# A change to a kernel

A Trainium2 kernel in raw Bass. Each change is traced through the code before it is run; then its result is given, and at the end why.

## The inputs

From the reference program:

~~~python
kernel_name = 'mk_conv_seq_d2_conv_nchw256_r2_9fb0ec'
_drawn_inputs = setup_inputs
def setup_inputs(seed: int=0):
    np.random.seed(seed)
    _w = jnp.asarray
    def _rec_inputs():
        import jax
        import jax.numpy as jnp
        _gk = jax.random.key(seed)
        x = 7.22e-05 + 1 * jax.random.normal(jax.random.fold_in(_gk, 1), (8, 128, 32, 32), jnp.float32)
        return x
    x = _rec_inputs()
    def _L0_conv_setup():
        import jax, jax.numpy as jnp
        import numpy as np
        C = 128
        C_BAR = C // 8
        key = jax.random.key(seed)
        ks = jax.random.split(key, 8)
        B, H, W = (8, 32, 32)
        s = lambda fan_in: 1.0 / np.sqrt(fan_in)
        x = jax.random.normal(ks[0], (B, C, H, W), dtype=jnp.float32)
        Wf = jax.random.normal(ks[1], (C_BAR, C), dtype=jnp.float32) * s(C)
        bf = jax.random.normal(ks[2], (C_BAR,), dtype=jnp.float32) * 0.01
        Wg = jax.random.normal(ks[3], (C_BAR, C), dtype=jnp.float32) * s(C)
        bg = jax.random.normal(ks[4], (C_BAR,), dtype=jnp.float32) * 0.01
        Wh = jax.random.normal(ks[5], (C, C), dtype=jnp.float32) * s(C)
        bh = jax.random.normal(ks[6], (C,), dtype=jnp.float32) * 0.01
        gamma = jnp.full((1,), 0.5, dtype=jnp.float32)
        return {'x': x, 'Wf': Wf, 'bf': bf, 'Wg': Wg, 'bg': bg, 'Wh': Wh, 'bh': bh, 'gamma': gamma}
    _L0_conv_all = _L0_conv_setup()
    _L0_conv_in = {k: v for k, v in _L0_conv_all.items() if k in ('Wf', 'bf', 'Wg', 'bg', 'Wh', 'bh', 'gamma')}
    del _L0_conv_all
    def _L1_conv_setup():
        import jax, jax.numpy as jnp
        import numpy as np
        NUM_GROUPS = 32
        NUM_FEATURES = 128
        EPS = 1e-05
        key = jax.random.key(seed)
        x = jax.random.normal(key, (32, NUM_FEATURES, 32, 32), dtype=jnp.float32)
        gamma = jnp.ones((NUM_FEATURES,), jnp.float32)
        beta = jnp.zeros((NUM_FEATURES,), jnp.float32)
        return {'x': x, 'gamma': gamma, 'beta': beta}
    _L1_conv_all = _L1_conv_setup()
    _L1_conv_in = {k: v for k, v in _L1_conv_all.items() if k in ('gamma', 'beta')}
    del _L1_conv_all
    return {'x': x, 'L0_conv_Wf': _L0_conv_in['Wf'], 'L0_conv_bf': _L0_conv_in['bf'], 'L0_conv_Wg': _L0_conv_in['Wg'], 'L0_conv_bg': _L0_conv_in['bg'], 'L0_conv_Wh': _L0_conv_in['Wh'], 'L0_conv_bh': _L0_conv_in['bh'], 'L0_conv_gamma': _L0_conv_in['gamma'], 'L1_conv_gamma': _L1_conv_in['gamma'], 'L1_conv_beta': _L1_conv_in['beta']}
def setup_inputs(seed=0):
    import zlib
    import numpy as np
    out = dict(_drawn_inputs(seed))
    spreads = {'L1_conv_gamma': (1.0, 0.2), 'L1_conv_beta': (0.0, 0.1)}
    factors = {'L0_conv_bf': 5.102, 'L0_conv_bg': 8.0, 'L0_conv_bh': 3.777}
    for name, (base, spread) in spreads.items():
        noise = np.random.default_rng([zlib.crc32(name.encode()), seed]).standard_normal(out[name].shape)
        drawn = base * np.exp(spread * noise) if base else spread * noise
        out[name] = jnp.asarray(drawn.astype(out[name].dtype))
    for name, factor in factors.items():
        out[name] = (out[name] * factor).astype(out[name].dtype)
    return out
~~~

## The kernel

This version passes the check below. Lines that stand in the diff are not repeated here, as marked.

~~~python
from contextlib import ExitStack
import numpy as np
import concourse.bass as bass
# ... lines 4 to 9 stand in the diff
AX_X = mybir.AxisListType.X
P = 128
BANK = 512
E_SLOTS = 4
# ... lines 14 to 22 stand in the diff
    KP = 4 * 16
    assert C == P and B % 2 == 0 and T % E_SLOTS == 0
    with ExitStack() as ctx:
        def sb(name, shape, dt=F32):
            return ctx.enter_context(nc.sbuf_tensor(name, shape, dt))
        def ps(name, shape):
            return ctx.enter_context(nc.psum_tensor(name, shape, F32))
        def sem(name):
            return ctx.enter_context(nc.semaphore(name))
        x_all = sb("x_all", [P, B, N])
# ... lines 33 to 39 stand in the diff
        g_parts = [sb(f"g_parts{i}", [P, N], F32R) for i in range(2)]
        values = [sb(f"values{i}", [P, T, P]) for i in range(2)]
        probs = [sb(f"probs{i}", [P, N]) for i in range(E_SLOTS)]
        vnorm = [sb(f"vnorm{i}", [P, P]) for i in range(E_SLOTS)]
        nmax = sb("nmax", [P, T])
# ... lines 45 to 52 stand in the diff
        mhalf = sb("mhalf", [P, B])
        cos = sb("cos", [P, P])
        nabs = sb("nabs", [P, P])
        top = sb("top", [P, 8])
        top_at = sb("top_at", [P, 8], U32)
        top_f = sb("top_f", [P, 8])
        member = [sb(f"member{i}", [P, P]) for i in range(PARTNERS)]
        memberT = sb("memberT", [P, P])
        mom = sb("mom", [P, 2 * B])
        msq = sb("msq", [P, B])
        var = sb("var", [P, B])
        inv = sb("inv", [P, B])
        scl = sb("scl", [P, B])
        msc = sb("msc", [P, B])
        shf = sb("shf", [P, B])
# ... lines 68 to 77 stand in the diff
        fg_ready = sem("fg_ready")
        v_proj = sem("v_proj")
        v_ready = sem("v_ready")
        scores = sem("scores")
        max_ready = sem("max_ready")
        exp_done = sem("exp_done")
        rinv_ready = sem("rinv_ready")
# ... lines 85 to 97 stand in the diff
        memberT_ready = sem("memberT_ready")
        mom_made = sem("mom_made")
        var_ready = sem("var_ready")
        inv_ready = sem("inv_ready")
        shift_ready = sem("shift_ready")
        v_out = sem("v_out")
        a_out = sem("a_out")
# ... lines 105 to 144 stand in the diff
                nc.gpsimd.tensor_tensor(rnorm[:, b:b + 1], nsq[:, b:b + 1], mhalf[:, 0:1],
                                        ALU.pow).then_inc(rnorm_ready, 1)
            pool.wait_ge(var_ready, 1)
# ... lines 148 to 159 stand in the diff
                    act.wait_ge(probs_used, g + 1 - E_SLOTS)
# ... lines 161 to 204 stand in the diff
                act.wait_ge(a_out, n + 1)
                act.dma_start(out[b], y_all[:, b, :]).then_inc(stored, 16)
        @block.vector
        def _(dve):
            def row_max(g, t):
                dve.wait_ge(scores, g + 1)
                nc.vector.reduce_max(nmax[:, t % T:t % T + 1], s_ps[t % 2][:, :], AX_X,
                                     negate=True).then_inc(max_ready, 1)
            def normalise_values(g, t, par, fresh=False):
                dve.wait_ge(exp_done, g + 1)
                nc.vector.reciprocal(rinv[:, t:t + 1], rsum[:, t:t + 1]).then_inc(rinv_ready, 1)
                dve.wait_ge(rinv_ready, g + 1)
                if not fresh:
# ... lines 218 to 296 stand in the diff
            step(nc.vector.tensor_copy(top_f[:, :], top_at[:, :]))
            for k in range(PARTNERS):
                step(nc.vector.scalar_tensor_tensor(member[k][:, :], wd[:, IOTA:IOTA + P], top_f[:, k + 1:k + 2],
                                                    ident if k == 0 else member[k - 1][:, :],
                                                    ALU.is_equal, ALU.add))
            dve.wait_ge(member_T, 1)
            nc.vector.tensor_copy(memberT[:, :], w_ps[:, 0:P]).then_inc(memberT_ready, 1)
            dve.wait_ge(mom_made, 1)
            step(nc.vector.tensor_scalar(mom[:, :], o_ps[:, 0:2 * B], 1.0 / ((PARTNERS + 1) * N), None, ALU.mult))
            step(nc.vector.tensor_tensor(msq[:, :], mom[:, 0:B], mom[:, 0:B], ALU.mult))
# ... lines 307 to 333 stand in the diff
                for h in halves:
                    last = nc.tensor.matmul(s_ps[t % 2][:, h], f_parts[par][:, t * P:(t + 1) * P],
                                            g_parts[par][:, h], start=True, stop=True)
                last.then_inc(scores, 1)
            def attend(g, t):
                pe.wait_ge(vn_ready, g + 1)
                for h in halves:
# ... lines 341 to 406 stand in the diff
def kernel(x, L0_conv_Wf, L0_conv_bf, L0_conv_Wg, L0_conv_bg, L0_conv_Wh, L0_conv_bh, L0_conv_gamma,
           L1_conv_gamma, L1_conv_beta):
    import concourse.bacc as bacc
    from concourse.bass_utils import run_bass_kernel_spmd
    f32 = np.float32
    a = {k: np.asarray(v) for k, v in locals().items() if k.startswith(("x", "L"))}
    B, C, Hh, Ww = a["x"].shape
    CB = a["L0_conv_Wf"].shape[0]
    wide = np.zeros((P, WIDE), f32)
    wide[:, WFG:WFG + P] = np.concatenate([a["L0_conv_Wf"].T] * 4 + [a["L0_conv_Wg"].T] * 4, axis=1)
    wide[:, WHT:WHT + P] = a["L0_conv_Wh"].T
# ... lines 418 to 431 stand in the diff
    build(nc, *args)
    r = run_bass_kernel_spmd(nc, [arrays], core_ids=[0])
    return r.results[0]["out_dram"].reshape(B, C, Hh, Ww)
~~~

## The check

Each version is built for the chip and then run in the instruction-level simulator with its race detector on. The run must end, and the outputs must be finite and agree with the reference within bounds. A version can fail by a data race, a semaphore race, a deadlock, NaN or inf, wrong values, a read of memory that it has not written, or a refusal by the build. The simulator fills memory that was never written with NaN and refuses most reads of bytes that still belong to an earlier tile.

## Change 1, to the kernel above

~~~diff
--- before.py
+++ after.py
@@ -4,6 +4,7 @@
 from concourse import mybir
 F32 = mybir.dt.float32
 F32R = mybir.dt.float32r
+BF16 = mybir.dt.bfloat16
 U32 = mybir.dt.uint32
 ALU = mybir.AluOpType
 ACT = mybir.ActivationFunctionType
@@ -14,9 +15,10 @@
 PARTNERS = 3
 NORM_FLOOR = 1e-12
 GN_EPS = 1e-5
-WFG, WHT, BH, IDENT, IOTA, WIDE = 0, 128, 256, 384, 512, 640
-C_BFG, C_NMASK, C_GAMMA, C_GNG, C_GNB, COLS = 0, 1, 2, 3, 4, 5
-def build(nc, x, wide, cols, out):
+WARM_UPS = 8
+WFG, BFG, NMASK, GAMMA, GNG, GNB, WHT = 0, 128, 129, 130, 131, 132, 133
+BH, IDENT, IOTA, WIDE = WHT + 128, WHT + 256, WHT + 384, WHT + 512
+def build(nc, x, wide, out):
     B, C, N = x.shape
     T = N // P
     H = N // BANK
@@ -33,7 +35,7 @@
         y_all = sb("y_all", [P, B, N])
         x_cur = sb("x_cur", [P, N])
         wd = sb("wd", [P, WIDE])
-        cl = sb("cl", [P, COLS])
+        warm = sb("warm", [P, BANK], BF16)
         fg32 = sb("fg32", [P, N])
         fg_neg = sb("fg_neg", [P, N], F32R)
         f_parts = [sb(f"f_parts{i}", [P, N], F32R) for i in range(2)]
@@ -45,8 +47,10 @@
         rsum = sb("rsum", [P, T])
         rinv = sb("rinv", [P, T])
         squares = sb("squares", [P, N])
-        y_n = sb("y_n", [P, N])
-        y_nT = sb("y_nT", [P, T, P])
+        y_cur = sb("y_cur", [P, N])
+        yT = sb("yT", [P, T, P])
+        gram_rows = sb("gram_rows", [P, P])
+        last_halves = sb("last_halves", [P, 2, H])
         stats = sb("stats", [P, 2 * B])
         nsq = sb("nsq", [P, B])
         rnorm = sb("rnorm", [P, B])
@@ -68,10 +72,14 @@
         s_ps = [ps(f"s_ps{i}", [P, N]) for i in range(2)]
         o_ps = ps("o_ps", [P, N])
         w_ps = ps("w_ps", [P, N])
+        head_in = [sem("head_in0"), sem("head_in1")]
         x_in = [sem("x_in0"), sem("x_in1")]
+        wfg_in = sem("wfg_in")
         const_in = sem("const_in")
         cur_in = sem("cur_in")
-        set_up = sem("set_up")
+        warm_set = sem("warm_set")
+        halves_set = sem("halves_set")
+        zeros_set = sem("zeros_set")
         fg_proj = sem("fg_proj")
         fg_copied = sem("fg_copied")
         neg_ready = sem("neg_ready")
@@ -85,13 +93,16 @@
         vn_ready = sem("vn_ready")
         probs_used = sem("probs_used")
         y_ready = sem("y_ready")
+        y_kept = sem("y_kept")
         sq_ready = sem("sq_ready")
+        sums_ready = sem("sums_ready")
         nsq_ready = sem("nsq_ready")
         rnorm_ready = sem("rnorm_ready")
-        yn_ready = sem("yn_ready")
         yT_made = sem("yT_made")
         yT_ready = sem("yT_ready")
         gram_made = sem("gram_made")
+        gram_scaled = sem("gram_scaled")
+        gram_turned = sem("gram_turned")
         gram_added = sem("gram_added")
         tail = sem("tail")
         member_T = sem("member_T")
@@ -105,40 +116,52 @@
         stored = sem("stored")
         ident = wd[:, IDENT:IDENT + P]
         halves = [slice(h * BANK, (h + 1) * BANK) for h in range(H)]
+        TH = T // H
+        L = B - 1
         ACT_IMAGES = [b for b in range(B) if b % 3 == 2]
         VEC_IMAGES = [b for b in range(B) if b % 3 != 2]
+        def image(stack, b):
+            return stack[:, bass.ds(b, 1), :].rearrange("p a n -> p (a n)")
+        def run_stages(engine, stage):
+            stage(0, 0, first=True, previous=False, turn=False)
+            stage(1, 1, turn=False)
+            with engine.Fori(0, B // 2 - 2) as i:
+                stage(2 * i + 2, 0, x_count=16 * i + 32)
+                stage(2 * i + 3, 1, x_count=16 * i + 32)
+            stage(B - 2, 0, load_ahead=False, x_count=8 * B)
+            stage(B - 1, 1, project=False)
         block = ctx.enter_context(nc.Block())
         @block.sync
         def _(sp):
             def load(b, par):
                 sp.dma_start(x_all[:, b, :], x[b]).then_inc(x_in[par], 16)
-            def stage(b, par, load_ahead=True, first=False):
-                sp.wait_ge(v_proj, b + 1)
-                sp.wait_ge(x_in[1 - par], 16 * ((b + 1 - (1 - par)) // 2 + 1) if first else 8 * (b + 1 - (1 - par)) + 16)
-                sp.dma_start(x_cur[:, :], x_all[:, b + 1, :]).then_inc(cur_in, 16)
-                if load_ahead:
-                    load(b + 2, par)
-            sp.dma_start(x_cur[:, :], x[0]).then_inc(cur_in, 16)
-            sp.dma_start(cl[:, :], cols).then_inc(const_in, 16)
-            load(0, 0)
+            def stage(b, par, first=False, previous=True, turn=True, project=True, load_ahead=True, x_count=16):
+                if project:
+                    sp.wait_ge(v_proj, b + 1)
+                    sp.wait_ge(x_in[1 - par], x_count)
+                    sp.dma_start(x_cur[:, :], x_all[:, b + 1, :]).then_inc(cur_in, 16)
+                    if load_ahead:
+                        load(b + 2, par)
+                if previous:
+                    sp.wait_ge(y_ready, b)
+                    sp.dma_start(y_all[:, b - 1, :], y_cur[:, :]).then_inc(y_kept, 16)
+            for h in range(H):
+                sp.dma_start(x_all[:, 0, halves[h]], x[0][:, halves[h]]).then_inc(head_in[h], 16)
             load(1, 1)
-            sp.wait_ge(x_in[0], 16)
-            stage(0, 0, first=True)
-            with sp.Fori(0, B // 2 - 2) as i:
-                for k in range(2):
-                    stage(2 * i + 1 + k, 1 - k)
-            stage(B - 3, 1)
-            stage(B - 2, 0, load_ahead=False)
+            run_stages(sp, stage)
             for n, b in enumerate(VEC_IMAGES):
                 sp.wait_ge(v_out, n + 1)
                 sp.dma_start(out[b], y_all[:, b, :]).then_inc(stored, 16)
             sp.wait_ge(stored, 16 * B)
         @block.gpsimd
         def _(pool):
-            nc.gpsimd.memset(mhalf[:, :], -0.5).then_inc(set_up, 1)
-            pool.wait_ge(set_up, 5)
+            nc.gpsimd.memset(mhalf[:, :], -0.5).then_inc(halves_set, 1)
+            pool.wait_ge(halves_set, 1)
             for b in range(B):
-                pool.wait_ge(sq_ready, b + 1)
+                if b < L:
+                    pool.wait_ge(sq_ready, b + 1)
+                else:
+                    pool.wait_ge(sums_ready, 1)
                 nc.gpsimd.tensor_scalar(nsq[:, b:b + 1], stats[:, b + B:b + B + 1], NORM_FLOOR ** 2, None,
                                         ALU.max).then_inc(nsq_ready, 1)
                 pool.wait_ge(nsq_ready, b + 1)
@@ -148,12 +171,11 @@
             nc.gpsimd.tensor_tensor(inv[:, :], var[:, :], mhalf[:, :], ALU.pow).then_inc(inv_ready, 1)
         @block.scalar
         def _(act):
-            act.dma_start(wd[:, :], wide).then_inc(const_in, 16)
-            def copy_fg(b):
-                act.wait_ge(fg_proj, b + 1)
-                act.wait_ge(fg_ready, 2 * b)
-                nc.scalar.activation(fg32[:, :], w_ps[:, :], ACT.Identity,
-                                     bias=cl[:, C_BFG:C_BFG + 1]).then_inc(fg_copied, 1)
+            act.dma_start(wd[:, 0:WHT], wide[:, 0:WHT]).then_inc(wfg_in, 16)
+            act.dma_start(wd[:, WHT:WIDE], wide[:, WHT:WIDE]).then_inc(const_in, 16)
+            def copy_fg(columns):
+                nc.scalar.activation(fg32[:, columns], w_ps[:, columns], ACT.Identity,
+                                     bias=wd[:, BFG:BFG + 1]).then_inc(fg_copied, 1)
             def exp(g, t, fresh=False):
                 act.wait_ge(max_ready, g + 1)
                 if not fresh:
@@ -161,44 +183,41 @@
                 nc.scalar.activation(probs[t % E_SLOTS][:, :], s_ps[t % 2][:, :], ACT.Exp,
                                      bias=nmax[:, t % T:t % T + 1],
                                      accum_out=rsum[:, t % T:t % T + 1]).then_inc(exp_done, 1)
-            def square(b):
-                act.wait_ge(y_ready, b + 1)
-                nc.scalar.activation(squares[:, :], y_all[:, bass.ds(b, 1), :].rearrange("p a n -> p (a n)"),
-                                     ACT.Square, accum_out=stats[:, bass.ds(b + B, 1)]).then_inc(sq_ready, 1)
-            def normalise(b):
-                act.wait_ge(rnorm_ready, b + 1)
-                nc.scalar.activation(y_n[:, :], y_all[:, bass.ds(b, 1), :].rearrange("p a n -> p (a n)"),
-                                     ACT.Copy, scale=rnorm[:, bass.ds(b, 1)]).then_inc(yn_ready, 1)
-            def copy_yT(b):
-                act.wait_ge(yT_made, b + 1)
-                act.wait_ge(gram_added, b + 1)
-                nc.scalar.activation(y_nT[:, :, :].rearrange("p t c -> p (t c)"), w_ps[:, :],
-                                     ACT.Copy).then_inc(yT_ready, 1)
-            def stage(b, project=True, previous=True, first=False):
+            def stage(b, par, first=False, previous=True, turn=True, project=True, load_ahead=True, x_count=16):
                 for t in range(T):
                     if project or t + 2 < T:
                         exp(b * T + t + 2, t + 2, fresh=first and t + 2 < E_SLOTS)
                     if t == 0 and previous:
-                        square(b - 1)
+                        act.wait_ge(y_ready, b)
+                        nc.scalar.activation(squares[:, :], y_cur[:, :], ACT.Square,
+                                             accum_out=stats[:, bass.ds(b - 1 + B, 1)]).then_inc(sq_ready, 1)
                     if t == 1 and project:
-                        copy_fg(b + 1)
-                    if t == 1 and previous:
-                        normalise(b - 1)
+                        act.wait_ge(fg_proj, b + 1 + H)
+                        act.wait_ge(fg_ready, 2 * b + H + 2)
+                        copy_fg(slice(0, N))
                     if t == 3 and previous:
-                        copy_yT(b - 1)
-            act.wait_ge(const_in, 32)
-            copy_fg(0)
+                        act.wait_ge(yT_made, b)
+                        nc.scalar.activation(yT[:, :, :].rearrange("p t c -> p (t c)"), w_ps[:, :],
+                                             ACT.Copy).then_inc(yT_ready, 1)
+            act.wait_ge(wfg_in, 16)
+            for h in range(H):
+                act.wait_ge(fg_proj, h + 1)
+                copy_fg(halves[h])
             exp(0, 0, fresh=True)
             exp(1, 1, fresh=True)
-            stage(0, previous=False, first=True)
-            with act.Fori(0, B // 2 - 1) as i:
-                for k in range(2):
-                    stage(2 * i + 1 + k)
-            stage(B - 1, project=False)
-            square(B - 1)
-            normalise(B - 1)
-            copy_yT(B - 1)
+            run_stages(act, stage)
+            act.wait_ge(y_ready, L + 1)
+            nc.scalar.activation(squares[:, halves[0]], y_all[:, L, halves[0]], ACT.Square,
+                                 accum_out=last_halves[:, 1, 0:1]).then_inc(sq_ready, 1)
+            act.wait_ge(yT_made, L + 1)
+            act.wait_ge(gram_made, L)
+            nc.scalar.activation(yT[:, 0:TH, :].rearrange("p t c -> p (t c)"), s_ps[0][:, halves[0]],
+                                 ACT.Copy).then_inc(yT_ready, 1)
+            act.wait_ge(y_ready, L + 2)
+            nc.scalar.activation(squares[:, halves[1]], y_all[:, L, halves[1]], ACT.Square,
+                                 accum_out=last_halves[:, 1, 1:2]).then_inc(sq_ready, 1)
             act.wait_ge(shift_ready, 1)
+            act.wait_ge(y_kept, 16 * L)
             for n, b in enumerate(ACT_IMAGES):
                 nc.scalar.activation(y_all[:, b, :], y_all[:, b, :], ACT.Identity, bias=shf[:, b:b + 1],
                                      scale=scl[:, b:b + 1]).then_inc(a_out, 1)
@@ -218,79 +237,96 @@
                     dve.wait_ge(probs_used, g + 1 - E_SLOTS)
                 nc.vector.tensor_scalar(vnorm[t % E_SLOTS][:, :], values[par][:, t, :], rinv[:, t:t + 1], None,
                                         ALU.mult).then_inc(vn_ready, 1)
-            def split_fg(b, par):
-                dve.wait_ge(fg_copied, b + 1)
-                nc.vector.tensor_scalar(fg_neg[:, :], fg32[:, :], cl[:, C_NMASK:C_NMASK + 1], None,
+            def high_parts(columns):
+                nc.vector.tensor_scalar(fg_neg[:, columns], fg32[:, columns], wd[:, NMASK:NMASK + 1], None,
                                         ALU.mult).then_inc(neg_ready, 1)
-            def parts_g(b, par):
-                dve.wait_ge(neg_ready, b + 1)
-                nc.vector.tensor_tensor(g_parts[par][0:KP, :], fg32[KP:P, :], fg_neg[KP:P, :].bitcast(F32),
+            def parts(to, rows, columns):
+                nc.vector.tensor_tensor(to[0:KP, columns], fg32[rows, columns], fg_neg[rows, columns].bitcast(F32),
                                         ALU.add).then_inc(fg_ready, 1)
-            def parts_f(b, par):
-                nc.vector.tensor_tensor(f_parts[par][0:KP, :], fg32[0:KP, :], fg_neg[0:KP, :].bitcast(F32),
-                                        ALU.add).then_inc(fg_ready, 1)
+            f_rows, g_rows = slice(0, KP), slice(KP, P)
             def add_value_bias(b, par):
                 dve.wait_ge(v_proj, b + 1)
                 bias = wd[:, BH:BH + P].rearrange("p (a c) -> p a c", a=1).to_broadcast([P, T, P])
                 nc.vector.tensor_tensor(values[par][:, :, :], w_ps[:, :].rearrange("p (t c) -> p t c", c=P),
                                         bias, ALU.add).then_inc(v_ready, 1)
-            def residual(b):
+            def residual(b, first):
                 dve.wait_ge(probs_used, T * (b + 1))
-                nc.vector.scalar_tensor_tensor(y_all[:, bass.ds(b, 1), :].rearrange("p a n -> p (a n)"), o_ps[:, :],
-                                               cl[:, C_GAMMA:C_GAMMA + 1],
-                                               x_all[:, bass.ds(b, 1), :].rearrange("p a n -> p (a n)"),
+                if not first:
+                    dve.wait_ge(y_kept, 16 * b)
+                    dve.wait_ge(sq_ready, b)
+                    dve.wait_ge(yT_made, b)
+                nc.vector.scalar_tensor_tensor(y_cur[:, :], o_ps[:, :], wd[:, GAMMA:GAMMA + 1], image(x_all, b),
                                                ALU.mult, ALU.add,
                                                accum_out=stats[:, bass.ds(b, 1)]).then_inc(y_ready, 1)
-            def add_gram(b):
+            def scale_gram(b, product):
                 dve.wait_ge(gram_made, b + 1)
+                dve.wait_ge(rnorm_ready, b + 1)
+                nc.vector.tensor_scalar(gram_rows[:, :], product, rnorm[:, bass.ds(b, 1)], 1.0 / B,
+                                        ALU.mult, ALU.mult).then_inc(gram_scaled, 1)
+            def add_gram(b, turned):
+                dve.wait_ge(gram_turned, b + 1)
                 dve.wait_ge(gram_added, b + 1)
-                nc.vector.tensor_tensor(cos[:, :], w_ps[:, 0:P], cos[:, :], ALU.add).then_inc(gram_added, 1)
-            def stage(b, par, project=True, previous=True, first=False, gram=True):
+                nc.vector.scalar_tensor_tensor(cos[:, :], turned, rnorm[:, bass.ds(b, 1)], cos[:, :],
+                                               ALU.mult, ALU.add).then_inc(gram_added, 1)
+            def stage(b, par, first=False, previous=True, turn=True, project=True, load_ahead=True, x_count=16):
                 for t in range(T):
                     normalise_values(b * T + t, t, par, fresh=first and t < E_SLOTS)
                     if t == 0 and previous:
-                        residual(b - 1)
+                        residual(b - 1, first=not turn)
+                    if t == 0 and turn:
+                        scale_gram(b - 2, w_ps[:, 0:P])
                     if project or t + 2 < T:
                         row_max(b * T + t + 2, t + 2)
-                    if t == 1 and gram:
-                        add_gram(b - 2)
+                    if t == 1 and turn:
+                        add_gram(b - 2, w_ps[:, BANK:BANK + P])
                     if project:
                         if t == 2:
-                            split_fg(b + 1, 1 - par)
-                            parts_g(b + 1, 1 - par)
+                            dve.wait_ge(fg_copied, b + 1 + H)
+                            high_parts(slice(0, N))
+                            dve.wait_ge(neg_ready, b + 1 + H)
+                            parts(g_parts[1 - par], g_rows, slice(0, N))
                         if t == 3:
-                            parts_f(b + 1, 1 - par)
+                            parts(f_parts[1 - par], f_rows, slice(0, N))
                         if t == 6:
                             add_value_bias(b + 1, 1 - par)
+            nc.vector.memset(warm[:, :], 0.0).then_inc(warm_set, 1)
             for i in range(2):
-                nc.vector.memset(f_parts[i][KP:P, :].bitcast(F32), 0.0).then_inc(set_up, 1)
-                nc.vector.memset(g_parts[i][KP:P, :].bitcast(F32), 0.0).then_inc(set_up, 1)
+                nc.vector.memset(f_parts[i][KP:P, :].bitcast(F32), 0.0).then_inc(zeros_set, 1)
+                nc.vector.memset(g_parts[i][KP:P, :].bitcast(F32), 0.0).then_inc(zeros_set, 1)
             nc.vector.memset(cos[:, :], 0.0).then_inc(gram_added, 1)
-            dve.wait_ge(set_up, 5)
-            dve.wait_ge(const_in, 32)
-            split_fg(0, 0)
-            parts_g(0, 0)
-            parts_f(0, 0)
-            add_value_bias(0, 0)
+            dve.wait_ge(wfg_in, 16)
+            for h in range(H):
+                dve.wait_ge(fg_copied, h + 1)
+                high_parts(halves[h])
+                dve.wait_ge(neg_ready, h + 1)
+                parts(g_parts[0], g_rows, halves[h])
+            parts(f_parts[0], f_rows, slice(0, 2 * P))
+            parts(f_parts[0], f_rows, slice(2 * P, N))
             row_max(0, 0)
             row_max(1, 1)
-            stage(0, 0, previous=False, first=True, gram=False)
-            stage(1, 1, gram=False)
-            with dve.Fori(0, B // 2 - 2) as i:
-                for k in range(2):
-                    stage(2 * i + 2 + k, k)
-            stage(B - 2, 0)
-            stage(B - 1, 1, project=False)
-            residual(B - 1)
-            add_gram(B - 2)
-            add_gram(B - 1)
+            dve.wait_ge(const_in, 16)
+            add_value_bias(0, 0)
+            run_stages(dve, stage)
+            dve.wait_ge(probs_used, T * B)
+            for h in range(H):
+                nc.vector.scalar_tensor_tensor(y_all[:, L, halves[h]], o_ps[:, halves[h]], wd[:, GAMMA:GAMMA + 1],
+                                               x_all[:, L, halves[h]], ALU.mult, ALU.add,
+                                               accum_out=last_halves[:, 0, h:h + 1]).then_inc(y_ready, 1)
+            scale_gram(L - 1, w_ps[:, 0:P])
+            dve.wait_ge(yT_made, L + 2)
+            nc.vector.tensor_copy(yT[:, TH:T, :].rearrange("p t c -> p (t c)"), s_ps[0][:, halves[1]]).then_inc(yT_ready, 1)
+            add_gram(L - 1, w_ps[:, BANK:BANK + P])
+            dve.wait_ge(sq_ready, L + 2)
+            nc.vector.tensor_tensor(stats[:, :].rearrange("p (a b) -> p a b", a=2)[:, :, L:L + 1], last_halves[:, :, 0:1],
+                                    last_halves[:, :, 1:2], ALU.add).then_inc(sums_ready, 1)
+            scale_gram(L, s_ps[1][:, 0:P])
+            add_gram(L, s_ps[1][:, BANK:BANK + P])
             steps = [0]
             def step(instruction):
                 steps[0] += 1
                 instruction.then_inc(tail, 1)
                 dve.wait_ge(tail, steps[0])
             dve.wait_ge(gram_added, B + 1)
-            step(nc.vector.tensor_scalar(cos[:, :], cos[:, :], 1.0 / B, None, ALU.mult))
             step(nc.vector.scalar_tensor_tensor(nabs[:, :], cos[:, :], -1.0, cos[:, :], ALU.mult, ALU.min))
             step(nc.vector.max(top[:, :], nabs[:, :]))
             step(nc.vector.max_index(top_at[:, :], top[:, :], nabs[:, :]))
@@ -307,27 +343,23 @@
             nc.vector.scalar_tensor_tensor(var[:, :], mom[:, B:2 * B], GN_EPS, msq[:, :], ALU.add,
                                            ALU.subtract).then_inc(var_ready, 1)
             dve.wait_ge(inv_ready, 1)
-            step(nc.vector.tensor_scalar(scl[:, :], inv[:, :], cl[:, C_GNG:C_GNG + 1], None, ALU.mult))
+            step(nc.vector.tensor_scalar(scl[:, :], inv[:, :], wd[:, GNG:GNG + 1], None, ALU.mult))
             step(nc.vector.tensor_tensor(msc[:, :], mom[:, 0:B], scl[:, :], ALU.mult))
-            nc.vector.tensor_scalar(shf[:, :], msc[:, :], -1.0, cl[:, C_GNB:C_GNB + 1], ALU.mult,
+            nc.vector.tensor_scalar(shf[:, :], msc[:, :], -1.0, wd[:, GNB:GNB + 1], ALU.mult,
                                     ALU.add).then_inc(shift_ready, 1)
             dve.wait_ge(shift_ready, 1)
+            dve.wait_ge(y_kept, 16 * L)
             for b in VEC_IMAGES:
                 nc.vector.tensor_scalar(y_all[:, b, :], y_all[:, b, :], scl[:, b:b + 1], shf[:, b:b + 1],
                                         ALU.mult, ALU.add).then_inc(v_out, 1)
         @block.tensor
         def _(pe):
-            def project_fg(b, x_sem, x_count):
-                pe.wait_ge(x_sem, x_count)
-                for h in halves:
-                    last = nc.tensor.matmul(w_ps[:, h], wd[:, WFG:WFG + P],
-                                            x_all[:, bass.ds(b, 1), h].rearrange("p a n -> p (a n)"),
-                                            start=True, stop=True)
-                last.then_inc(fg_proj, 1)
-            def project_values(b):
-                pe.wait_ge(cur_in, 16 * (b + 1))
+            def project_fg(b, h):
+                return nc.tensor.matmul(w_ps[:, halves[h]], wd[:, WFG:WFG + P], image(x_all, b)[:, halves[h]],
+                                        start=True, stop=True)
+            def project_values(source):
                 for t in range(T):
-                    last = nc.tensor.matmul(w_ps[:, t * P:(t + 1) * P], x_cur[:, t * P:(t + 1) * P],
+                    last = nc.tensor.matmul(w_ps[:, t * P:(t + 1) * P], source[:, t * P:(t + 1) * P],
                                             wd[:, WHT:WHT + P], start=True, stop=True)
                 last.then_inc(v_proj, 1)
             def score(t, par):
@@ -341,66 +373,85 @@
                     last = nc.tensor.matmul(o_ps[:, h], vnorm[t % E_SLOTS][:, :], probs[t % E_SLOTS][:, h],
                                             start=(t == 0), stop=(t == T - 1))
                 last.then_inc(probs_used, 1)
-            def transpose_y(b):
-                pe.wait_ge(yn_ready, b + 1)
-                for t in range(T):
-                    last = nc.tensor.transpose(w_ps[:, t * P:(t + 1) * P], y_n[:, t * P:(t + 1) * P], ident)
+            def transposes(source, to, tiles):
+                for t in tiles:
+                    last = nc.tensor.transpose(to[:, t * P:(t + 1) * P], source[:, t * P:(t + 1) * P], ident)
                 last.then_inc(yT_made, 1)
-            def gram(b):
-                pe.wait_ge(yT_ready, b + 1)
-                for t in range(T):
-                    last = nc.tensor.matmul(w_ps[:, 0:P], y_nT[:, t, :], y_nT[:, t, :], start=(t == 0),
-                                            stop=(t == T - 1))
-                last.then_inc(gram_made, 1)
-            def stage(b, par, project=True, previous=True, x_count=None):
+            def turn_gram(b, to):
+                pe.wait_ge(gram_scaled, b + 1)
+                nc.tensor.transpose(to, gram_rows[:, :], ident).then_inc(gram_turned, 1)
+            def stage(b, par, first=False, previous=True, turn=True, project=True, load_ahead=True, x_count=16):
                 for t in range(T):
                     if project or t + 2 < T:
                         pe.wait_ge(exp_done, b * T + t + 1)
                         if t + 2 == T:
-                            pe.wait_ge(fg_ready, 2 * b + 4)
+                            pe.wait_ge(fg_ready, 2 * b + 4 + H)
+                        if first and t == 0:
+                            pe.wait_ge(fg_ready, 2 + H)
                         score((t + 2) % T, par if t + 2 < T else 1 - par)
                     if t == 0 and previous:
                         pe.wait_ge(y_ready, b)
                     attend(b * T + t, t)
+                    if t == 0 and turn:
+                        turn_gram(b - 2, w_ps[:, BANK:BANK + P])
                     if t == 1 and project:
-                        if previous:
+                        if first:
+                            pe.wait_ge(v_ready, 1)
+                        elif turn:
                             pe.wait_ge(gram_added, b)
-                        else:
-                            pe.wait_ge(v_ready, 1)
-                        project_fg(b + 1, x_in[1 - par], x_count)
+                        pe.wait_ge(x_in[1 - par], x_count)
+                        for h in range(H):
+                            last = project_fg(b + 1, h)
+                        last.then_inc(fg_proj, 1)
                     if t == 3 and previous:
                         if project:
-                            pe.wait_ge(fg_copied, b + 2)
+                            pe.wait_ge(fg_copied, b + 1 + H)
                         else:
                             pe.wait_ge(gram_added, b)
-                        transpose_y(b - 1)
+                        transposes(y_cur, w_ps, range(T))
                     if t == 5 and project:
                         if previous:
                             pe.wait_ge(yT_ready, b)
                         else:
-                            pe.wait_ge(fg_copied, 2)
-                        project_values(b + 1)
+                            pe.wait_ge(fg_copied, 1 + H)
+                        pe.wait_ge(cur_in, 16 * (b + 1))
+                        project_values(x_cur)
                 if previous:
                     if project:
                         pe.wait_ge(v_ready, b + 2)
-                    gram(b - 1)
-            pe.wait_ge(const_in, 32)
-            project_fg(0, x_in[0], 16)
-            pe.wait_ge(set_up, 5)
-            pe.wait_ge(fg_copied, 1)
-            project_values(0)
-            pe.wait_ge(fg_ready, 2)
+                    pe.wait_ge(yT_ready, b)
+                    for t in range(T):
+                        last = nc.tensor.matmul(w_ps[:, 0:P], yT[:, t, :], yT[:, t, :], start=(t == 0),
+                                                stop=(t == T - 1))
+                    last.then_inc(gram_made, 1)
+            pe.wait_ge(warm_set, 1)
+            for _ in range(WARM_UPS):
+                nc.tensor.matmul(o_ps[:, halves[0]], warm[:, 0:P], warm[:, :], start=True, stop=True)
+            pe.wait_ge(wfg_in, 16)
+            for h in range(H):
+                pe.wait_ge(head_in[h], 16)
+                project_fg(0, h).then_inc(fg_proj, 1)
+            pe.wait_ge(zeros_set, 4)
+            pe.wait_ge(fg_copied, H)
+            pe.wait_ge(const_in, 16)
+            project_values(x_all[:, 0, :])
+            pe.wait_ge(fg_ready, 1 + H)
             score(0, 0)
             score(1, 0)
-            stage(0, 0, previous=False, x_count=16)
-            with pe.Fori(0, B // 2 - 1) as i:
-                stage(2 * i + 1, 1, x_count=16 * i + 32)
-                stage(2 * i + 2, 0, x_count=16 * i + 32)
-            stage(B - 1, 1, project=False)
-            pe.wait_ge(gram_added, B)
-            transpose_y(B - 1)
-            gram(B - 1)
-            pe.wait_ge(tail, 5 + PARTNERS)
+            run_stages(pe, stage)
+            for h in range(H):
+                pe.wait_ge(y_ready, L + 1 + h)
+                transposes(y_all[:, L, :], s_ps[0], range(h * TH, (h + 1) * TH))
+                if h == 0:
+                    turn_gram(L - 1, w_ps[:, BANK:BANK + P])
+            for h in range(H):
+                pe.wait_ge(yT_ready, L + 1 + h)
+                for t in range(h * TH, (h + 1) * TH):
+                    last = nc.tensor.matmul(s_ps[1][:, 0:P], yT[:, t, :], yT[:, t, :], start=(t == 0),
+                                            stop=(t == T - 1))
+            last.then_inc(gram_made, 1)
+            turn_gram(L, s_ps[1][:, BANK:BANK + P])
+            pe.wait_ge(tail, 4 + PARTNERS)
             nc.tensor.transpose(w_ps[:, 0:P], member[PARTNERS - 1][:, :], ident).then_inc(member_T, 1)
             pe.wait_ge(memberT_ready, 1)
             nc.tensor.matmul(o_ps[:, 0:2 * B], memberT[:, :], stats[:, :], start=True, stop=True).then_inc(mom_made, 1)
@@ -418,14 +469,13 @@
     wide[:, BH:BH + P] = a["L0_conv_bh"][None, :]
     wide[:, IDENT:IDENT + P] = np.eye(P, dtype=f32)
     wide[:, IOTA:IOTA + P] = np.arange(P, dtype=f32)[None, :]
-    cols = np.zeros((P, COLS), f32)
-    cols[:, C_BFG] = np.concatenate([a["L0_conv_bf"]] * 4 + [a["L0_conv_bg"]] * 4)
+    wide[:, BFG] = np.concatenate([a["L0_conv_bf"]] * 4 + [a["L0_conv_bg"]] * 4)
     low = np.repeat(np.array([0, 1, 0, 1, 0, 0, 1, 1], f32), CB)
-    cols[:, C_NMASK] = np.where(low > 0, f32(-1), f32(0))
-    cols[:, C_GAMMA] = a["L0_conv_gamma"][0]
-    cols[:, C_GNG] = a["L1_conv_gamma"]
-    cols[:, C_GNB] = a["L1_conv_beta"]
-    arrays = {"x_dram": np.ascontiguousarray(a["x"].reshape(B, C, Hh * Ww)), "wide_dram": wide, "cols_dram": cols}
+    wide[:, NMASK] = np.where(low > 0, f32(-1), f32(0))
+    wide[:, GAMMA] = a["L0_conv_gamma"][0]
+    wide[:, GNG] = a["L1_conv_gamma"]
+    wide[:, GNB] = a["L1_conv_beta"]
+    arrays = {"x_dram": np.ascontiguousarray(a["x"].reshape(B, C, Hh * Ww)), "wide_dram": wide}
     nc = bacc.Bacc("TRN2", target_bir_lowering=False, num_devices=1)
     args = [nc.dram_tensor(k, v.shape, F32, kind="ExternalInput").ap() for k, v in arrays.items()]
     args.append(nc.dram_tensor("out_dram", (B, C, Hh * Ww), F32, kind="ExternalOutput").ap())
~~~

### Trace

1. Hunks in order.
 - Constants: BF16, WARM_UPS, and a new `wide` layout with WHT=133, WIDE=645. `cols` goes away.
 - Buffers: `warm`, `y_cur`, `yT`, `gram_rows` and `last_halves` replace `cl`, `y_n`, `y_nT`.
 - Semaphores: `head_in`, `wfg_in`, `warm_set`, `halves_set`, `zeros_set`, `y_kept`, `sums_ready`, `gram_scaled`, `gram_turned` are added; `set_up`, `yn_ready` go.
 - SP: half loads of image 0, and `y_cur` copied to `y_all` by DMA.
 - Pool: image L waits on `sums_ready`.
 - ACT: split weight load, projection copies by halves, squares of `y_cur`, and a split tail for image 7.
 - DVE: high/low parts by slices, residual into `y_cur`, `scale_gram`/`add_gram`, split tail.
 - PE: warm-up matmuls, gram on raw y, transposed gram, split tail in `s_ps`.
 - Host: columns packed into `wide`.

 Sizes: B=8, N=1024, T=8, H=2, L=7, TH=4. Each PSUM tensor is two banks.

2. Do the image loads match their counts? `load(1,1)` gives x_in[1]=16, and stage 0 waits 16 there. It then issues `load(2,0)`, and stage 1 waits x_in[0]>=16. The loop has two trips. At i=0 stages 2 and 3 wait 32 (images 3, 4); at i=1 stages 4 and 5 wait 48 (images 5, 6); stage 6 waits 64 (image 7). Each load on a semaphore is issued after the preceding one was waited for, so one load is in flight per semaphore.

3. Are the weights there before use? `wfg_in` covers columns 0:133, so the FG weights, BFG, NMASK, GAMMA, GNG and GNB. ACT, DVE and PE each wait for it. Values, bias and identity come later; PE waits `const_in` before `project_values`, and DVE before `add_value_bias`.

4. Head counts. `fg_proj` and `fg_copied` reach 2. `fg_ready` gets two g halves and two f slices, so 4. `score(0,0)` and `score(1,0)` need f columns 0:256; the wait `1 + H`=3 covers them. Stage 0 waits 4 before the third tile. Stage b adds one `fg_proj` and two `fg_ready`, so `b + 1 + H` and `2 * b + 4 + H` agree: 3 and 6 at b=0, 9 and 18 at b=6. The upper rows are covered by `zeros_set` 4.

5. Is `y_cur` overwritten too early? `residual(b-1)` in stage b writes it. From stage 2 on, `dve.wait_ge(y_kept, 16 * b)`, `sq_ready` and `yT_made` cover the three readers: stage 2 waits 16, 1, 1 and stage 7 waits 96, 6, 6. Seven copies reach 112, which is the `16 * L` awaited before the final normalisation.

6. `w_ps` through a middle stage, b=3. Gram 1 sits in columns 0:128. DVE scales it, PE transposes `gram_rows` into bank 1 after `gram_scaled` 2, and DVE adds it after `gram_turned` 2, raising `gram_added` to 3. PE waits for 3 before `project_fg`. Transposes wait `fg_copied` 6, values wait `yT_ready` 3, and the gram waits `v_ready` 5. At stage 1 no wait stands at the projection, but PE has waited `vn_ready` 9 and `y_ready` 1, raised by DVE instructions behind `add_value_bias(1)`. VectorE is strict FIFO, and self-waits on `rinv_ready` lie between, so that read is done.

7. Does the loop stall? In stage b PE scores tile 2, then waits for the residual. DVE needs only the earlier exp and probs counts for that, then `scale_gram`, whose `rnorm_ready` follows the square made a stage earlier. `row_max` follows scores already issued. No cycle appears.

8. Operand legality and sums. `warm` is a bf16 pair into fp32 `o_ps`, later overwritten by `start=True`. The [P,2,1] add writes stats columns 7 and 15. `gram_rows` scaled by r_i/B, transposed and scaled by r_j, gives the mean cosine. The removed 1/B step leaves 4+3=7 tail steps, matching `tail, 4 + PARTNERS`. DVE rereads `last_halves[:, 0]` only after `yT_made` 9, which needs `y_ready` 9.

9. The tail of image 7. `yT_ready` stands at 7 after stage 7, all raised by ACT. PE transposes tiles 0..3 into bank 0 of `s_ps[0]` (`yT_made` 8), turns gram 6, then transposes tiles 4..7 into bank 1 (`yT_made` 9). ACT copies the first half with `.then_inc(yT_ready, 1)`. DVE copies the second: `nc.vector.tensor_copy(yT[:, TH:T, :]...).then_inc(yT_ready, 1)`. One semaphore, two engines.

10. Which increment can meet `pe.wait_ge(yT_ready, L + 1 + h)` at h=0, value 8? Intended is ACT's. DVE's copy waits for its preceding `gram_made` 7 and `rnorm_ready` 7, then `yT_made` 9. `yT_made` 9 follows PE's `y_ready` 9 and `gram_scaled` 7. None of these depends on ACT's copy of `yT[:, 0:TH, :]`: `rnorm_ready` 7 needs only `sq_ready` 7, from stage 7. ACT itself must do the half square, then its waits, then its copy, and nothing holds DVE back for it.

11. So with ACT late, DVE's increment takes 7 to 8, and PE passes the h=0 wait and reads tiles 0..3 while ACT has not written them. The Trainium skill's overview says engines run in parallel and synchronise only through semaphores; here the value 8 does not name its increment. At h=1, value 9 needs both and is sound. In the usual timing ACT may well finish first, but the order is not enforced.

12. Other shared semaphores: `stored` is raised from two queues but waited only at its total, 128. `sq_ready` is ACT's alone, `yT_made` and `gram_made` are PE's, and `y_ready` is DVE's. `last_halves` is summed after `sq_ready` 9. `s_ps[1]` is free, because `attend(63)` followed the last exp.

13. Weighing: loop counts, banks and values close. One fault remains, the wait for `yT_ready` 8 that either ACT or DVE can meet. It is present in the ordering whatever the schedule; the data hazard on `yT[:, 0:TH]` is its consequence. A race detector should report the semaphore first.

Verdict before the run: it fails with a semaphore race (chance of passing: 6 in 100).

### Result

The version failed with a semaphore race.

~~~text
SemaphoreRace: DVE (I-1029) increments semaphore 129:yT_ready from 8 to 9 and is not ordered after PE (I-1684)'s wait for it >= 8, which can be met by Activation (I-469) (incremented it to 8) and also by this update: on hardware the wait may pass after either.
~~~

## Trying a fix

Steps 10 and 11 found this: Activation (I-469) is the first-half copy, DVE (I-1029) the second, and PE (I-1684) the wait for 8. DVE's increment must be ordered after the ACT increment that this wait counts; a DVE wait for `L + 1` supplies that.

~~~diff
--- before.py
+++ after.py
@@ -315,4 +315,5 @@
             scale_gram(L - 1, w_ps[:, 0:P])
             dve.wait_ge(yT_made, L + 2)
+            dve.wait_ge(yT_ready, L + 1)
             nc.vector.tensor_copy(yT[:, TH:T, :].rearrange("p t c -> p (t c)"), s_ps[0][:, halves[1]]).then_inc(yT_ready, 1)
             add_gram(L - 1, w_ps[:, BANK:BANK + P])
~~~

Only ACT can now raise `yT_ready` to 8, and DVE raises it to 9 afterwards, so both PE waits name their copies. No count or space changes. The new wait closes no cycle: ACT's copy needs `y_ready` 8, `yT_made` 8 and `gram_made` 7, all reached without DVE's copy. The remaining risk is a fault in the tail or values that the first report hid; the printed orders seem sound. Chance of passing: 88 in 100.

The patched version passed the check.

The pass confirms the forecast under the check; the patched version was not run on a chip. The patch cures the fault but adds more order than needed: DVE's copy, and the DVE work behind it, now wait for ACT's copy, so the two can no longer overlap. "DVE's increment must be ordered after the ACT increment" is too strong. A semaphore of its own for DVE's copy, awaited at h=1, would need no order between the copies.

## Why change 1 failed

A wait for at least a count proves only that the count was reached. A later increment is safe if it is ordered after the wait, or after the increments that the wait counted; the failing version had neither order. Before the change, `copy_yT` on ACT was the only increment of `yT_ready`, so each value named its copy.

A chip could be harmed too: the Trainium skill's architecture overview says engines run in parallel and synchronise only through semaphores, so a late ACT could give a silently wrong gram.

The trace in hindsight. The verdict before the run was right. Steps 9 to 11 decided it, and they hold.

Step 6 is false in "At stage 1 no wait stands at the projection": `pe.wait_ge(x_in[1 - par], x_count)` stands there with 16. It does not order `w_ps`, so the closing by `vn_ready` 9 and `y_ready` 1 holds.

Step 7 is false in "DVE needs only the earlier exp and probs counts": from stage 2, `residual` also waits `y_kept`, `sq_ready` and `yT_made`, at 16, 1 and 1 there. All three are raised for an earlier image, so no cycle follows.

The patched version, unchanged apart from the one added wait, settles the doubts on stalls, counts and operands under the check. No second fault was named.

To carry over. When a copy formerly made by one engine is split over two, check whether both halves raise the same semaphore. If a consumer waits for an intermediate value to use one particular half, list every increment that can produce that value and what orders them.
